# A change to a kernel

A Trainium2 kernel in raw Bass. Each change is traced through the code before it is run; then its result is given, and at the end why.

## The inputs

From the reference program:

~~~python
kernel_name = 'mk_macaron_d1_jaxref_r4_c60d41'
~~~

The reference program's inputs, by name, type and shape:

~~~text
L0_attn_x: float32 [16, 512, 256]
L0_attn_Wq: float32 [256, 256]
L0_attn_bq: float32 [256]
L0_attn_Wk: float32 [256, 256]
L0_attn_bk: float32 [256]
L0_attn_Wv: float32 [256, 256]
L0_attn_bv: float32 [256]
L0_attn_W0: float32 [256, 256]
L0_attn_b0: float32 [256]
L0_ffn_W_base: float32 [256, 256]
L0_ffn_b_base: float32 [256]
L0_ffn_W_enc: float32 [8, 256, 64]
L0_ffn_b_enc: float32 [8, 64]
L0_ffn_W_dec: float32 [8, 64, 256]
L0_ffn_b_dec: float32 [8, 256]
L0_ffn_W_down: float32 [8, 256, 64]
L0_ffn_b_down: float32 [8, 64]
L0_ffn_W_up: float32 [8, 64, 256]
L0_ffn_b_up: float32 [8, 256]
L0_ffn_connected_idx: int32 [8]
~~~

## The kernel

This version passes the check below. Parts that the changes do not touch are left out, as marked.

~~~python
from contextlib import ExitStack
import numpy as np
import concourse.bass as bass
from concourse import mybir
F32 = mybir.dt.float32
BF16 = mybir.dt.bfloat16
I32 = mybir.dt.int32
ALU = mybir.AluOpType
ACT = mybir.ActivationFunctionType
AX = mybir.AxisListType
B, S, D = 16, 512, 256
H, HD = 16, 16
N, R = 8, 64
T = S // 128
C = D // 128
G = H // 4
NP = N // 2
EPS = 1e-5
SCALE = 1.0 / 4.0
BLOCKS = 6
KB = BLOCKS * HD
# ... lines 22 to 28 stand in the diff
    d = np.arange(D)
    cos = np.cos(ang)[:, d // 2].T.reshape(C, 128, S)
# ... lines 31 to 37 stand in the diff
        self.number, self.odd = number, odd % 2
    def __add__(self, d):
        return Batch(self.number + d, self.odd + d)
    def __sub__(self, d):
# ... lines 42 to 47 stand in the diff
    def at(self, b, event):
        value = (b.number * self.per + event + 1) * self.unit
        return self.sem, max(value, 0) if isinstance(value, int) else value
QK = (("qk", 0, (15, 1)), ("ro1", 0, (16, 0)), ("ro2", 0, (17, 0)), ("ro3", 0, (18, 0)),
      ("ro1", 1, (17, 0)), ("ro2", 1, (18, 1)), ("ro3", 1, (19, 1)),
      ("qk", 2, (19, 0)), ("ro1", 2, (19, 1)), ("ro2", 2, (20, 1)), ("ro3", 2, (21, 1)),
      ("qk", 3, (20, 0)), ("ro1", 3, (20, 1)), ("ro2", 3, (22, 0)), ("ro3", 3, (23, 0)))
def schedule(do, i, now, old, new, load):
    p, n = i - 1, i + 1
    def step(name, *args):
        if name in do:
            do[name](*args)
    def dense(s, half):
        at = (s, half)
        if new and at == (16, 0): step("qk", n, 1)
        if now and half == 0 and s in (4, 8, 12, 16): step("mt", i, s // 4 - 1)
        if old:
            if at == (0, 0): step("op", p, 0)
            if at == (5, 0): step("tr", p, 1, 0)
            if at == (5, 1): step("tr", p, 1, 1)
            if at == (6, 0): step("en", p, 1, 0)
            if at == (7, 0): step("en", p, 1, 1)
            if at == (8, 1): step("en", p, 1, 2)
            if at == (9, 0): step("en", p, 1, 3)
            if at == (10, 0): step("zs", p, 1)
            for k, when in ((0, (13, 0)), (1, (14, 0)), (2, (16, 1)), (3, (17, 0))):
                if at == when:
                    step("gr", p, 1, k, 0)
                    step("gr", p, 1, k, 1)
# ... lines 77 to 122 left out
        if now:
# ... lines 124 to 126 left out
            if at == (22, 1):
                step("nt", i, 2)
                step("nt", i, 3)
        if old:
            if at == (22, 0): step("up", p, 1, 0)
            if at == (22, 1):
                step("up", p, 1, 1)
                step("store", p)
        if load:
            if at == (12, 1): step("load", i + 2)
            if at == (17, 0): step("st", i + 2, 0, 0)
            if at == (17, 1):
                step("st", i + 2, 0, 1)
                step("rs", i + 2, 0)
            if at == (18, 1):
                step("lx", i + 2, 0, 0)
                step("lx", i + 2, 0, 1)
        if at == (23, 0) and new:
            step("va", n, 0)
            step("va", n, 1)
        if at == (23, 1):
            if now: step("ot", i)
            if load:
                step("tr", i + 2, 0, 0)
                step("tr", i + 2, 0, 1)
    for s in range(24):
        for half in (0, 1):
            if now:
                if 5 <= s < 21: step("s2", i, s - 5, half)
                if s < 16: step("s1", i, s, half)
# ... lines 157 to 172 stand in the diff
    with engine.Fori(0, trips) as k:
        one(2, k * 2 + 2, 0)
        one(3, k * 2 + 3, 1)
    for i in range(2 + 2 * trips, B + 1):
        known(i)
def macaron(nc, x_in, Wq, bq, Wk, bk, Wv, bv, W0, b0, W_base, b_base, W_enc, b_enc, W_dec, b_dec, W_down, b_down,
            W_up, b_up, connected_idx, const, out):
    with ExitStack() as ctx:
        def sb(name, shape, dt=F32):
            return ctx.enter_context(nc.sbuf_tensor(name, shape, dt))
        def sem(name):
            return ctx.enter_context(nc.semaphore(name))
        def sig(name, per, unit=1):
            return Signal(sem(name), per, unit)
        w_q, w_k, w_v, w_0, w_b = (sb(n, [128, C, D]) for n in ("w_q", "w_k", "w_v", "w_0", "w_b"))
        w_e = sb("w_e", [128, C, N, R])
        wd_all = sb("wd_all", [128, C, N, R])
        wu_all = sb("wu_all", [R + 1, N, D])
        gram_w = sb("gram_w", [128, NP, GT])
        bqk = sb("bqk", [128, 2, C])
        bd_t = sb("bd_t", [R, N])
        bd_sum = sb("bd_sum", [128, N])
        bdec = sb("bdec", [128, C, N])
        bv_bc, b0_bc = sb("bv_bc", [128, D]), sb("b0_bc", [128, D])
        be3 = sb("be3", [3, N * R], BF16)
        ones3 = sb("ones3", [3, 128], BF16)
        ones = sb("ones", [128, 128])
        cst = sb("cst", [128, sum(CONST.values())])
        ident_b = sb("ident_b", [128, 128], BF16)
        cidx = sb("cidx", [128, N])
        power = sb("power", [128, T, 1])
# ... lines 204 to 207 left out
        ident = v["ident"]
        xin = sb("xin", [128, T, D])
        x1 = [sb(f"x1_{o}", [128, T, D]) for o in range(2)]
        x2 = sb("x2", [128, T, D])
        xn = [sb(f"xn{s}", [128, T, D + 1 if s < 2 else D]) for s in range(2)]
        xn.append(sb("xn2", [128, T, D]))
        xT = [sb(f"xT{s}", [128, C, S]) for s in range(3)]
        stats, mv, rs = ([sb(f"{n}{s}", [128, T, w]) for s in range(3)] for n, w in (("st", 6), ("mv", 2), ("rs", 1)))
        h = [sb(f"h{f}", [128, T, N * R]) for f in range(2)]
        sx, sxx = ([sb(f"{n}{f}", [128, C]) for f in range(2)] for n in ("sx", "sxx"))
        r = [sb(f"r{f}", [128, NP]) for f in range(2)]
        z = [sb(f"z{f}", [128, N]) for f in range(2)]
        loss = [sb(f"loss{f}", [128, N]) for f in range(2)]
        tiny = [sb(f"tiny{f}", [128, 4]) for f in range(2)]
        key = [sb(f"key{f}", [128, 2, N]) for f in range(2)]
        adapter = [sb(f"adapter{f}", [128, 1], I32) for f in range(2)]
        zt = [sb(f"zt{f}", [128, C, N]) for f in range(2)]
        wd = [sb(f"wd{f}", [128, C, R]) for f in range(2)]
        wu = [sb(f"wu{f}", [R + 1, D]) for f in range(2)]
        bdn = [sb(f"bdn{f}", [R, 1]) for f in range(2)]
        mid = [sb(f"mid{f}", [R + 1, S]) for f in range(2)]
        qb = [sb(f"qb{k}", [128, S]) for k in range(2)]
        qs = [sb(f"qs{k}", [128, S]) for k in range(2)]
        parts = [sb(f"parts{k}", [128, 3, S], BF16) for k in range(2)]
        stack = [[sb(f"stack{o}{a}", [KB + 2, H, S], BF16) for a in range(2)] for o in range(2)]
        va = sb("va", [128, T, H, 32])
# ... lines 234 to 236 left out
        pr = sb("pr", [128, 2, 4, S])
        raw = sb("raw", [128, G, S])
        rz = sb("rz", [128, 2, H])
        on = xn[2]
        oT = xT[2]
        scratch = [[nc.dram_tensor(f"scratch{o}{k}", [8, HD, 3, S], BF16, kind="Internal").ap() for k in range(4)]
                   for o in range(2)]
# ... lines 244 to 249 stand in the diff
        gr_full = [sig(f"gr_full{f}", NP) for f in range(2)]
        cost_full = [sig(f"cost_full{f}", 1) for f in range(2)]
        dn_full = [sig(f"dn_full{f}", 1) for f in range(2)]
# ... lines 253 to 262 left out
        rs_done = [sig(f"rs_done{s}", 1) for s in range(3)]
# ... lines 264 to 266 left out
        h_done = [sig(f"h_done{f}", T) for f in range(2)]
        r_done = [sig(f"r_done{f}", NP) for f in range(2)]
# ... lines 269 to 271 left out
        pick = [sig(f"pick{f}", 6) for f in range(2)]
        sel = [sig(f"sel{f}", 3) for f in range(2)]
        mid_done = [sig(f"mid_done{f}", 1) for f in range(2)]
        up_done = [sig(f"up_done{f}", 2) for f in range(2)]
# ... lines 276 to 297 left out
        raw_done = sig("raw_done", G)
        rz_done = sig("rz_done", T)
        on_done = sig("on_done", T)
# ... lines 301 to 346 stand in the diff
            def maxima(b, g):
                sp.wait_ge(*mT_done.at(b, g))
                for n in range(2):
                    sp.dma_start(stack[b.odd][0][KB + n:KB + n + 1, 4 * g:4 * g + 4, :].rearrange("p a (t k) -> p (a t) k", k=128),
                                 mT[16 * n:16 * n + 16, g % 2, :]).then_inc(mq_done[g % 2].sem, 16)
            def stack_up(b, k):
                sp.wait_ge(*lo_done.at(b, k))
                sp.wait_ge(*ex_done.at(b - 2, H * T - 1))
                sp.dma_start(scratch[b.odd][k].rearrange("h d a n -> (h d) a n"), parts[k % 2][:]).then_inc(put_done[k].sem, 16)
                sp.wait_ge(*put_done[k].at(b, 0))
                for j, part in enumerate((Q_PARTS, K_PARTS)[k % 2]):
                    sp.dma_start(stack[b.odd][k % 2][HD * j:HD * j + HD, 8 * (k // 2):8 * (k // 2) + 8, :],
                                 scratch[b.odd][k][:, :, part, :].rearrange("h d n -> d h n")).then_inc(stacked[k].sem, 16)
            walk(sp, dict(load=load, store=store, mt=maxima, ro3=stack_up))
# ... lines 361 to 383 stand in the diff
                    pe.wait_ge(*stacked[2 * (hd // 8) + 1].at(b, 0))
                for t in range(2 * half, 2 * half + 2):
                    pe.wait_ge(*mx_done.at(b, T * hd + t - 2))
                    pe.matmul(bank1[:, t % 2, :], stack[b.odd][0][0:KB, hd, 128 * t:128 * t + 128],
                              stack[b.odd][1][0:KB, hd, :], start=True, stop=True).then_inc(s1_full.sem, 1)
            def s2(b, n, half):
# ... lines 390 to 392 left out
                for a in range(2 * half, 2 * half + 2):
                    pe.wait_ge(*ex_done.at(b, 4 * n + a - 2))
                    pe.matmul(bank2[:, a % 2, :], stack[b.odd][1][:, 4 * g + a, 128 * t:128 * t + 128],
                              stack[b.odd][0][:, 4 * g + a, :], start=True, stop=True).then_inc(s2_full.sem, 1)
            def pv(b, n):
# ... lines 398 to 403 left out
                for a in range(4):
                    last = pe.matmul(bank_o[32 * a:32 * a + 32, :], va[:, t, 4 * g + a, :], pr[:, n % 2, a, :],
                                     start=(t == 0), stop=(t == T - 1))
                last.then_inc(pv_done.sem, 1)
            def maxima(b, g):
                bank = late
                if g == 0:
                    pe.wait_ge(*x2_done.at(b - 1, 1))
                elif g == 1:
                    pe.wait_ge(*h_done[1].at(b - 1, 1))
                elif g == 2:
                    pe.wait_ge(*h_done[1].at(b - 1, T - 1))
                else:
                    pe.wait_ge(*r_done[1].at(b - 1, 1))
                pe.wait_ge(*mxl_done.at(b, g))
# ... lines 419 to 440 stand in the diff
                for c in range(C):
                    last = pe.matmul(bank, xT[f][:, c, 128 * t:128 * t + 128], w_e[:, c].rearrange("p n r -> p (n r)"),
# ... lines 443 to 455 stand in the diff
                    pe.matmul(bank[:, 0:D + 1], h[f][:, t, 128 * p:128 * p + 128], xn[f][:, t, :],
                              start=(t == 0), stop=(t == T - 1), skip_group_check=True)
                    for e in range(2):
                        hh = h[f][:, t, 128 * p + R * e:128 * p + R * e + R]
                        last = pe.matmul(bank[R * e:R * e + R, D + 1:GT], hh, hh, start=False, stop=(t == T - 1),
                                         skip_group_check=True)
# ... lines 462 to 482 stand in the diff
                    o = bank[:, D * (t % 2):D * (t % 2) + D]
                    for c in range(C):
                        pe.matmul(o, xT[f][:, c, 128 * t:128 * t + 128], w_b[:, c, :], start=(c == 0), stop=False)
                    if t == 0 and f == 0:
                        pe.wait_ge(*mid_done[f].at(b, 0))
                    last = pe.matmul(o, mid[f][:, 128 * t:128 * t + 128], wu[f][:], start=False, stop=True)
                last.then_inc(up_full[f].sem, 1)
            def project(b, k):
                bank = early[k % 2]
                if k == 0:
                    pe.wait_ge(*xT_done[2].at(b, C - 1))
                elif k >= 2:
                    pe.wait_ge(*qb_done.at(b, k - 2))
                w, m = (w_q, w_k)[k % 2], k // 2
                for c in range(C):
                    last = pe.matmul(bank, w[:, c, 128 * m:128 * m + 128], xT[2][:, c, :], start=(c == 0), stop=(c == C - 1))
                last.then_inc(qk_full.sem, 1)
            def values(b, half):
                bank = early[half]
                pe.wait_ge(*qb_done.at(b, 2 + half))
                pe.wait_ge(*on_done.at(b - 1, 2 + half))
                for t in range(2 * half, 2 * half + 2):
                    for c in range(C):
                        last = pe.matmul(bank[:, D * (t % 2):D * (t % 2) + D], xT[2][:, c, 128 * t:128 * t + 128],
                                         w_v[:, c, :], start=(c == 0), stop=(c == C - 1))
                last.then_inc(va_full.sem, 1)
            def natural(b, t):
                bank = early[t % 2]
                if t >= 2:
                    pe.wait_ge(*on_done.at(b, t - 2))
                elif not final(b):
# ... lines 514 to 516 left out
                for g in range(G):
                    last = pe.transpose(bank[:, 128 * g:128 * g + 128], raw[:, g, 128 * t:128 * t + 128], ident)
                last.then_inc(nt_full.sem, 1)
            def out_transposed(b):
                for c in range(C):
                    bank = early[c]
                    pe.wait_ge(*on_done.at(b, T - 1))
                    if not final(b):
                        pe.wait_ge(*va_done.at(b + 1, c))
                    for t in range(T):
                        last = pe.transpose(bank[:, 128 * t:128 * t + 128], on[:, t, 128 * c:128 * c + 128], ident)
                    last.then_inc(ot_full.sem, 1)
            def out_project(b, half):
                bank = late
                pe.wait_ge(*(x2_done.at(b, 0) if half else up_done[1].at(b - 1, 1)))
                if half == 0:
                    pe.wait_ge(*oT_done.at(b, C - 1))
                for t in range(2 * half, 2 * half + 2):
                    for c in range(C):
# ... lines 536 to 546 stand in the diff
                for a in range(2 * half, 2 * half + 2):
                    act.wait_ge(*s2_full.at(b, 4 * n + a))
                    act.activation(pr[:, n % 2, a, :], bank2[:, a % 2, :], ACT.Exp, scale=SCALE).then_inc(ex_done.sem, 1)
            def pv(b, n):
# ... lines 551 to 556 left out
            def maxima(b, g):
                bank = late
                act.wait_ge(*mt_full.at(b, g))
                act.wait_ge(*mq_done[g % 2].at(b, g // 2 - 1))
                act.copy(mT[:, g % 2, :], bank[0:32, 0:64].bitcast(BF16)).then_inc(mT_done.sem, 1)
            def transposed(b, s, c):
                if s < 2:
# ... lines 564 to 570 stand in the diff
                else:
                    if c == 0:
                        act.wait_ge(*x2_done.at(b - 2, 1))
                    act.wait_ge(*tr_full[s].at(b, c))
                    act.copy(xT[s][:, c, :], early[c]).then_inc(xT_done[s].sem, 1)
# ... lines 576 to 586 stand in the diff
            def project(b, k):
# ... lines 588 to 593 stand in the diff
                act.wait_ge(*(put_done[k - 2].at(b, 0) if k >= 2 else put_done[k + 2].at(b - 1, 0)))
                act.wait_ge(*rope_done.at(b, k))
                act.copy(parts[k % 2][:, 0, :], qb[k % 2][:]).then_inc(hi_done.sem, 1)
            def middle(b, k):
                act.wait_ge(*rest_done.at(b, k))
                act.copy(parts[k % 2][:, 1, :], qb[k % 2][:]).then_inc(mi_done.sem, 1)
            def out_transposed(b):
                for c in range(C):
                    if c == 0:
# ... lines 603 to 610 stand in the diff
            def link(ins):
# ... lines 612 to 657 stand in the diff
                    dve.wait_ge(*s1_full.at(b, T * hd + t))
                    dve.tensor_reduce(mx[:, hd // 4 % 2, e:e + 1], bank1[:, t % 2, :], AX.X, ALU.max).then_inc(mx_done.sem, 1)
            def split_maxima(b, g):
# ... lines 661 to 664 left out
                dve.tensor_tensor(mx2[:, g % 2, 1, :], mx[:, g % 2, :], mx2[:, g % 2, 0, :], ALU.subtract)\
                   .then_inc(mxl_done.sem, 1)
            def statistics(b, s, half):
                src = (xin, x2, x1[b.odd])[s]
                dve.wait_ge(*(x_loaded.at(b, 0), x2_done.at(b, half), up_done[0].at(b, half))[s])
                for t in range(2 * half, 2 * half + 2):
                    dve.bn_stats(stats[s][:, t, :], src[:, t, :]).then_inc(st_done[s].sem, 1)
# ... lines 672 to 675 left out
            def normalise(b, s, half):
                src = (xin, x2, x1[b.odd])[s]
                if half == 0:
                    if s == 2:
                        dve.wait_ge(*oT_done.at(b - 2, C - 1))
                    dve.wait_ge(*rs_done[s].at(b, 0))
                for t in range(2 * half, 2 * half + 2):
                    dve.tensor_scalar(xn[s][:, t, 0:D], src[:, t, :], mv[s][:, t, 0:1], rs[s][:, t, :],
                                      ALU.subtract, ALU.mult).then_inc(xn_done[s].sem, 1)
            def gram(b, f, p, part):
                if part == 0:
# ... lines 687 to 693 stand in the diff
                if p == NP - 1:
                    dve.wait_ge(*r_done[f].at(b, NP - 1))
# ... lines 696 to 702 stand in the diff
                step, t = pick[f], tiny[f]
                dve.wait_ge(*loss_done[f].at(b, 0))
                dve.tensor_reduce(t[:, 0:1], loss[f][:], AX.X, ALU.min).then_inc(step.sem, 1)
                dve.wait_ge(*step.at(b, 0))
                dve.scalar_tensor_tensor(out=key[f][:, 0, :], in0=loss[f][:], scalar=t[:, 0:1], in1=v["less"],
                                         op0=ALU.is_equal, op1=ALU.mult).then_inc(step.sem, 1)
                dve.wait_ge(*step.at(b, 1))
                dve.tensor_reduce(t[:, 1:2], key[f][:, 0, :], AX.X, ALU.min).then_inc(step.sem, 1)
                dve.wait_ge(*step.at(b, 2))
                dve.scalar_tensor_tensor(out=key[f][:, 1, :], in0=v["less"], scalar=t[:, 1:2], in1=cidx[:],
                                         op0=ALU.is_equal, op1=ALU.mult).then_inc(step.sem, 1)
                dve.wait_ge(*step.at(b, 3))
                dve.tensor_reduce(t[:, 2:3], key[f][:, 1, :], AX.X, ALU.add).then_inc(step.sem, 1)
# ... lines 716 to 722 stand in the diff
                dve.scalar_tensor_tensor(out=dst[:, q, :], in0=bank.rearrange("p (t d) -> p t d", d=D), scalar=0.5,
                                         in1=src[:, q, :], op0=ALU.mult, op1=ALU.add).then_inc(up_done[f].sem, 1)
            def values(b, half):
                if half == 0:
                    dve.wait_ge(*pv_done.at(b - 1, G * T - 1))
                bank = early[half]
                dve.wait_ge(*va_full.at(b, half))
                dve.tensor_tensor(va[:, 2 * half:2 * half + 2, :, 0:HD], bank.rearrange("p (t h d) -> p t h d", t=2, d=HD),
                                  bv_bc[:].rearrange("p (h d) -> p h d", d=HD).unsqueeze(1).to_broadcast([128, 2, H, HD]),
                                  ALU.add).then_inc(va_done.sem, 1)
            def swap(b, k):
# ... lines 734 to 737 left out
                dve.tensor_tensor(qs[k % 2][:], qs[k % 2][:], v["sin"][:, S * (k // 2):S * (k // 2) + S], ALU.mult).then_inc(sin_done.sem, 1)
            def low(b, k):
                dve.wait_ge(*mi_done.at(b, k))
                dve.tensor_tensor(parts[k % 2][:, 2, :], qb[k % 2][:], parts[k % 2][:, 1, :], ALU.subtract)\
                   .then_inc(lo_done.sem, 1)
            def natural(b, t):
# ... lines 744 to 746 left out
                rows = early[t % 2].rearrange("p (h e) -> p h e", e=32)
                dve.reciprocal(rz[:, t % 2, :], rows[:, :, HD]).then_inc(rz_done.sem, 1)
                dve.wait_ge(*rz_done.at(b, t))
                dve.tensor_tensor(on[:, t, :].rearrange("p (h d) -> p h d", d=HD), rows[:, :, 0:HD],
                                  rz[:, t % 2, :].unsqueeze(2).to_broadcast([128, H, HD]), ALU.mult).then_inc(on_done.sem, 1)
            def out_project(b, half):
                if half == 0:
                    dve.wait_ge(*stored.at(b - 1, 0))
                    dve.wait_ge(*b0_done.at(b, 0))
                bank = late
                dve.wait_ge(*op_full.at(b, half))
# ... lines 758 to 769 stand in the diff
                pool.tensor_scalar(rs[s][:], mv[s][:, :, 1:2], EPS, None, ALU.add).then_inc(eps_done[s].sem, 1)
                pool.wait_ge(*eps_done[s].at(b, 0))
                pool.tensor_tensor(rs[s][:], rs[s][:], power[:], ALU.pow).then_inc(rs_done[s].sem, 1)
            def bias_x1(b):
                pool.wait_ge(*xn_done[2].at(b, T - 1))
                x = x1[b.odd]
                pool.tensor_tensor(x[:], x[:], b0_bc[:].unsqueeze(1).to_broadcast([128, T, D]), ALU.add)\
                    .then_inc(b0_done.sem, 1)
            def rotate(b, k):
                q = qb[k % 2]
                pool.wait_ge(*sh_done.at(b, k))
                pool.tensor_tensor(q[:], q[:], v["cos"][:, S * (k // 2):S * (k // 2) + S], ALU.mult).then_inc(cos_done.sem, 1)
                pool.wait_ge(*cos_done.at(b, k))
                pool.wait_ge(*sin_done.at(b, k))
                pool.tensor_tensor(q[:], q[:], qs[k % 2][:], ALU.add).then_inc(rope_done.sem, 1)
            def rest(b, k):
                q = qb[k % 2]
                pool.wait_ge(*hi_done.at(b, k))
                pool.tensor_tensor(q[:], q[:], parts[k % 2][:, 0, :], ALU.subtract).then_inc(rest_done.sem, 1)
            def offsets(b, f):
                zs = z_step[f]
                pool.wait_ge(*loss_done[f].at(b - 1, 0))
                pool.wait_ge(*xT_done[f].at(b, C - 1))
                for c in range(C):
                    pool.sem_inc(passed, 1)
                    pool.tensor_scalar(zt[f][:, c, :], bdec[:, c, :], sx[f][:, c:c + 1], None, ALU.mult).then_inc(zs.sem, 1)
                pool.wait_ge(*zs.at(b, 1))
                pool.tensor_tensor(zt[f][:, 0, :], zt[f][:, 0, :], zt[f][:, 1, :], ALU.add).then_inc(zs.sem, 1)
                pool.wait_ge(*zs.at(b, 2))
                pool.tensor_tensor(zt[f][:, 0, :], zt[f][:, 0, :], bd_sum[:], ALU.add).then_inc(zs.sem, 1)
                pool.wait_ge(*zs.at(b, 3))
                pool.sem_inc(passed, 1)
# ... lines 802 to 807 stand in the diff
                n = pool.value_load(adapter[f][0:1, 0:1], min_val=0, max_val=N - 1)
                pool.tensor_copy(wd[f][:], wd_all[:, :, bass.ds(n, 1), :].rearrange("p c o r -> p c (o r)"))\
# ... lines 810 to 816 stand in the diff
def kernel(**inputs):
    import concourse.bacc as bacc
    from concourse.bass_utils import run_bass_kernel_spmd
    nc = bacc.Bacc("TRN2", target_bir_lowering=False, num_devices=1, dynamic_dma_scratch_size=1024)
    arrays, args = {}, []
    for name, a in [(n, inputs[n]) for n in _INS] + [("const", constants())]:
        a = np.ascontiguousarray(a)
        arrays[f"in_{name}_dram"] = a
        args.append(nc.dram_tensor(f"in_{name}_dram", a.shape, mybir.dt.from_np(a.dtype), kind="ExternalInput").ap())
    args.append(nc.dram_tensor("out_0_dram", (B, S, D), F32, kind="ExternalOutput").ap())
    macaron(nc, *args)
    r = run_bass_kernel_spmd(nc, [arrays], core_ids=[0])
    return r.results[0]["out_0_dram"]
~~~

## The check

Each version is built for the chip and then run in the instruction-level simulator with its race detector on. The run must end, and the outputs must be finite and agree with the reference within bounds. A version can fail by a data race, a semaphore race, a deadlock, NaN or inf, wrong values, a read of memory that it has not written, or a refusal by the build. The simulator fills memory that was never written with NaN and refuses most reads of bytes that still belong to an earlier tile. The race detector takes semaphore waits and drains, with what follows from them, as order. Queue order serves between TensorE's matmuls and transposes, except in the row-tile case below; on another engine it does not order a compute instruction's write after an earlier compute instruction's read, whatever the distance. It also counts as data races, when nothing orders them, two engines on one PSUM bank and 32-partition quadrant, reads included; two matmuls from different row tiles of one tiling mode into one bank and quadrant; and two Pool instructions in which different Q7 cores both read or both write the same 16 partitions, the cores being counted from each operand's start partition. A wait on an engine's compute instruction covers its earlier compute instructions. Most reads of SBUF or PSUM bytes last written under another tensor's name are refused, padding included.

## Change 1, to the kernel above

~~~diff
--- before.py
+++ after.py
@@ -22,7 +22,7 @@
 Q_PARTS = (0, 0, 1, 0, 2, 1)
 K_PARTS = (0, 1, 0, 2, 0, 1)
 GT = D + 1 + R
-CONST = dict(ident=128, cos=C * S, sin=C * S, half=N, less=N)
+CONST = dict(ident=128, half=N, less=N, cos=C * S, sin=C * S)
 def constants():
     inv = (np.float32(1.0) / np.float32(10000.0) ** (np.arange(0, D, 2, dtype=np.float32) / np.float32(D)))
     ang = np.arange(S, dtype=np.float32)[:, None] * inv.astype(np.float32)[None, :]
@@ -31,7 +31,7 @@
     sin = (np.sin(ang)[:, d // 2].T * np.where(d % 2, 1.0, -1.0)[:, None]).reshape(C, 128, S)
     n = np.arange(N)
     half = (np.arange(128)[:, None] // R == n[None, :] % 2)
-    rows = [np.eye(128), *cos, *sin, half, np.tile(n - N, (128, 1))]
+    rows = [np.eye(128), half, np.tile(n - N, (128, 1)), *cos, *sin]
     return np.concatenate([r.astype(np.float32) for r in rows], axis=1)
 class Batch:
     def __init__(self, number, odd):
@@ -42,6 +42,8 @@
         return self + (-d)
 def final(b):
     return isinstance(b.number, int) and b.number == B - 1
+def initial(b):
+    return isinstance(b.number, int) and b.number == 0
 class Signal:
     def __init__(self, sem, per, unit=1):
         self.sem, self.per, self.unit = sem, per, unit
@@ -157,16 +159,17 @@
                 if s in (3, 7, 11, 15) and half: step("ms", i, s // 4)
                 if 6 <= s < 22 and half == (s < 21): step("pv", i, s - 6)
             dense(s, half)
+def enter(do):
+    first = Batch(0, 0)
+    for name, args in (("load", ()), ("st", (0, 0)), ("st", (0, 1)), ("rs", (0,)), ("lx", (0, 0)), ("lx", (0, 1)),
+                       ("tr", (0, 0)), ("tr", (0, 1))):
+        if name in do:
+            do[name](first, *args)
 def walk(engine, do):
     def one(i, number, odd):
         schedule(do, Batch(number, odd), now=0 <= i < B, old=1 <= i <= B, new=i + 1 < B, load=i + 2 < B)
     def known(i):
         one(i, i, i)
-    first = Batch(0, 0)
-    for name, args in (("load", (first,)), ("st", (first, 0, 0)), ("st", (first, 0, 1)), ("rs", (first, 0)),
-                       ("lx", (first, 0, 0)), ("lx", (first, 0, 1)), ("tr", (first, 0, 0)), ("tr", (first, 0, 1))):
-        if name in do:
-            do[name](*args)
     for i in (-1, 0, 1):
         known(i)
     trips = (B - 4) // 2
@@ -244,6 +247,8 @@
         ps = ctx.enter_context(nc.psum_tensor("ps", [128, 8, 512], F32))
         bank1, bank2, bank_o = ps[:, 0:2, :], ps[:, 2:4, :], ps[:, 4, :]
         late, early = ps[:, 5, :], [ps[:, 6, :], ps[:, 7, :]]
+        def dense_bank(b, f, x):
+            return late if f == 1 and not final(b) else early[x % 2]
         op_full = sig("op_full", 2)
         tr_full = [sig(f"tr_full{s}", C) for s in range(3)]
         en_full = [sig(f"en_full{f}", T) for f in range(2)]
@@ -301,46 +306,55 @@
         oT_done = sig("oT_done", C)
         x2_done = sig("x2_done", 2)
         passed = sem("passed")
-        s_load = sem("s_load")
+        s_first = sem("s_first")
+        s_rest = sem("s_rest")
+        s_const = sem("s_const")
+        s_fill = sem("s_fill")
         s_row = sem("s_row")
         s_wt = sem("s_wt")
         s_v = sem("s_v")
         s_parts = sem("s_parts")
         s_dec = sem("s_dec")
         s_ready = sem("s_ready")
-        SP_LOADS = 25
+        FIRST_LOADS, REST_LOADS = 8, 18
         block = ctx.enter_context(nc.Block())
         @block.sync
         def _(sp):
-            def bring(dst, src):
-                sp.dma_start(dst, src).then_inc(s_load, 16)
-            with nc.allow_non_contiguous_dma(reason="small bias columns, once"):
-                bring(cst[:], const)
-                for w, a in ((w_q, Wq), (w_k, Wk), (w_v, Wv), (w_0, W0), (w_b, W_base)):
-                    bring(w[:], a.rearrange("(c p) n -> p c n", p=128))
-                for c in range(C):
-                    bring(w_e[:, c], W_enc[:, 128 * c:128 * c + 128, :].rearrange("n p r -> p n r"))
-                    bring(wd_all[:, c], W_down[:, 128 * c:128 * c + 128, :].rearrange("n p r -> p n r"))
-                    bring(bdec[:, c], b_dec[:, 128 * c:128 * c + 128].rearrange("n p -> p n"))
-                    bring(bqk[:, 0, c:c + 1], bq[128 * c:128 * c + 128].unsqueeze(1))
-                    bring(bqk[:, 1, c:c + 1], bk[128 * c:128 * c + 128].unsqueeze(1))
-                bring(wu_all[0:R], W_up.rearrange("n r d -> r n d"))
-                bring(wu_all[R:R + 1], b_up.unsqueeze(0))
-                bring(h[0][:, 0:2, :].rearrange("p a (b c) -> p (a b) c", c=D), W_dec.rearrange("(a b) r d -> (b r) a d", b=2))
-                bring(bd_t[:], b_down.rearrange("n r -> r n"))
-                bring(bv_bc[:], bv.partition_broadcast(128))
-                bring(b0_bc[:], b0.partition_broadcast(128))
-                bring(x2[R:R + 1, 0, :], b_base.unsqueeze(0))
-                bring(x1[0][0:1, 0:2, :], b_enc.rearrange("(o a) r -> o a r", o=1).rearrange("o (a b) r -> o a (b r)", a=2))
-                bring(cidx[:].bitcast(I32), connected_idx.partition_broadcast(128))
-            sp.wait_ge(s_parts, 1)
-            for n in range(3):
-                sp.dma_start(be3[n:n + 1, :], parts[0][0:1, n, :]).then_inc(s_row, 16)
             x_view = x_in.rearrange("b (t p) d -> b p t d", p=128)
             o_view = out.rearrange("b (t p) d -> b p t d", p=128)
             def load(b):
                 sp.wait_ge(*up_done[0].at(b - 1, 1))
                 sp.dma_start(xin[:], x_view[b.number]).then_inc(x_loaded.sem, 16)
+            def bring(signal, dst, src):
+                sp.dma_start(dst, src).then_inc(signal, 16)
+            enter(dict(load=load))
+            with nc.allow_non_contiguous_dma(reason="small bias columns, once"):
+                tables = CONST["ident"] + CONST["half"] + CONST["less"]
+                bring(s_first, cst[:, 0:tables], const[:, 0:tables])
+                bring(s_first, x1[0][0:1, 0:2, :],
+                      b_enc.rearrange("(o a) r -> o a r", o=1).rearrange("o (a b) r -> o a (b r)", a=2))
+                bring(s_first, cidx[:].bitcast(I32), connected_idx.partition_broadcast(128))
+                for c in range(C):
+                    bring(s_first, bdec[:, c], b_dec[:, 128 * c:128 * c + 128].rearrange("n p -> p n"))
+                bring(s_first, h[1][:, 0:2, :].rearrange("p a (b c) -> p (a b) c", c=D),
+                      W_dec.rearrange("(a b) r d -> (b r) a d", b=2))
+                for c in range(C):
+                    bring(s_first, w_e[:, c], W_enc[:, 128 * c:128 * c + 128, :].rearrange("n p r -> p n r"))
+                for c in range(C):
+                    bring(s_rest, wd_all[:, c], W_down[:, 128 * c:128 * c + 128, :].rearrange("n p r -> p n r"))
+                    bring(s_rest, bqk[:, 0, c:c + 1], bq[128 * c:128 * c + 128].unsqueeze(1))
+                    bring(s_rest, bqk[:, 1, c:c + 1], bk[128 * c:128 * c + 128].unsqueeze(1))
+                bring(s_rest, wu_all[0:R], W_up.rearrange("n r d -> r n d"))
+                bring(s_rest, wu_all[R:R + 1], b_up.unsqueeze(0))
+                bring(s_rest, x2[R:R + 1, 0, :], b_base.unsqueeze(0))
+                bring(s_rest, bd_t[:], b_down.rearrange("n r -> r n"))
+                for w, a in ((w_b, W_base), (w_q, Wq), (w_k, Wk)):
+                    bring(s_rest, w[:], a.rearrange("(c p) n -> p c n", p=128))
+                bring(s_rest, cst[:, tables:], const[:, tables:])
+                for w, a in ((w_v, Wv), (w_0, W0)):
+                    bring(s_rest, w[:], a.rearrange("(c p) n -> p c n", p=128))
+                bring(s_rest, bv_bc[:], bv.partition_broadcast(128))
+                bring(s_rest, b0_bc[:], b0.partition_broadcast(128))
             def store(b):
                 sp.wait_ge(*up_done[1].at(b, 1))
                 sp.dma_start(o_view[b.number], x2[:]).then_inc(stored.sem, 16)
@@ -361,23 +375,6 @@
             sp.wait_ge(*stored.at(Batch(B - 1, 1), 0))
         @block.tensor
         def _(pe):
-            pe.wait_ge(s_load, 16 * SP_LOADS)
-            w_dec = h[0][:, 0:2, :].rearrange("p a (b c) -> p (a b) c", c=D)
-            for p in range(NP):
-                for c in range(C):
-                    last = pe.transpose(ps[:, c, 128 * p:128 * p + 128], w_dec[:, p, 128 * c:128 * c + 128], ident)
-            last.then_inc(s_wt, 1)
-            pe.wait_ge(s_dec, 1)
-            for p in range(NP):
-                for c in range(C):
-                    w = h[1][:, c, 128 * p:128 * p + 128]
-                    last = pe.matmul(ps[:, 2 + p, 0:128], w, w, start=(c == 0), stop=(c == C - 1))
-                for c in range(C):
-                    w = h[1][:, c, 128 * p:128 * p + 128]
-                    last = pe.matmul(ps[:, 6, 8 * p:8 * p + N], w, bdec[:, c, :], start=(c == 0), stop=(c == C - 1))
-            last.then_inc(s_wt, 1)
-            pe.wait_ge(s_ready, 1)
-            pe.wait_ge(s_row, 48)
             def s1(b, hd, half):
                 if half == 0 and hd % 8 == 0:
                     pe.wait_ge(*stacked[2 * (hd // 8)].at(b, 0))
@@ -419,22 +416,23 @@
                 pe.transpose(bank[0:32, 0:64].bitcast(BF16), mx2[:, g % 2, :, :].rearrange("p a b -> p (a b)"),
                              ident_b[:]).then_inc(mt_full.sem, 1)
             def transposed(b, s, c):
-                bank = late if s == 1 else early[c]
+                bank = dense_bank(b, s, c)
                 pe.wait_ge(*xn_done[s].at(b, T - 1))
                 if s == 0:
                     pe.wait_ge(*va_done.at(b - 1, c))
                     pe.wait_ge(*oT_done.at(b - 2, c))
-                if s == 1 and c > 0:
+                if s == 1 and c > 0 and not final(b):
                     pe.wait_ge(*xT_done[1].at(b, c - 1))
                 for t in range(T):
                     last = pe.transpose(bank[:, 128 * t:128 * t + 128], xn[s][:, t, 128 * c:128 * c + 128], ident)
                 last.then_inc(tr_full[s].sem, 1)
             def encode(b, f, t):
-                bank = late if f else early[t % 2]
+                bank = dense_bank(b, f, t)
+                late_f = f and not final(b)
                 if t == 0:
                     pe.wait_ge(*xT_done[f].at(b, C - 1))
-                elif f or t >= 2:
-                    pe.wait_ge(*h_done[f].at(b, t - (1 if f else 2)))
+                elif late_f or t >= 2:
+                    pe.wait_ge(*h_done[f].at(b, t - (1 if late_f else 2)))
                 if f and t == 2 and not final(b):
                     pe.wait_ge(*mT_done.at(b + 1, 1))
                 pe.matmul(bank, ones3[:], be3[:], start=True, stop=False)
@@ -443,13 +441,14 @@
                                      start=False, stop=(c == C - 1))
                 last.then_inc(en_full[f].sem, 1)
             def gram(b, f, p, part):
-                bank = late if f else early[p % 2]
+                bank = dense_bank(b, f, p)
+                late_f = f and not final(b)
                 if part == 1:
                     pass
                 elif p == 0:
                     pe.wait_ge(*h_done[f].at(b, T - 1))
-                elif f or p >= 2:
-                    pe.wait_ge(*r_done[f].at(b, p - (1 if f else 2)))
+                elif late_f or p >= 2:
+                    pe.wait_ge(*r_done[f].at(b, p - (1 if late_f else 2)))
                 if f and p == 2 and part == 0 and not final(b):
                     pe.wait_ge(*mT_done.at(b + 1, 3))
                 for t in range(2 * part, 2 * part + 2):
@@ -462,21 +461,24 @@
                 if part == 1:
                     last.then_inc(gr_full[f].sem, 1)
             def cost(b, f):
-                bank = late if f else early[0]
+                bank = dense_bank(b, f, 0)
                 pe.wait_ge(*z_step[f].at(b, 4))
                 pe.wait_ge(*zm_done[f].at(b, 0))
                 pe.matmul(bank[:, 0:N], ones[:], zt[f][:, 0, :], start=True, stop=False)
                 pe.matmul(bank[:, 0:N], ones[:], z[f][:], start=False, stop=True).then_inc(cost_full[f].sem, 1)
             def down(b, f):
-                bank = late if f else early[1]
+                bank = dense_bank(b, f, 1)
+                if initial(b):
+                    pe.wait_ge(s_rest, 16 * REST_LOADS)
+                    pe.wait_ge(s_fill, 5)
                 pe.wait_ge(*sel[f].at(b, 2))
                 for c in range(C):
                     last = pe.matmul(bank[0:R, :], wd[f][:, c, :], xT[f][:, c, :], start=(c == 0), stop=(c == C - 1))
                 last.then_inc(dn_full[f].sem, 1)
             def up(b, f, half):
-                bank = late if f else early[half]
+                bank = dense_bank(b, f, half)
                 if half == 1:
-                    pe.wait_ge(*(up_done[1].at(b, 0) if f else mid_done[0].at(b, 0)))
+                    pe.wait_ge(*(up_done[1].at(b, 0) if f and not final(b) else mid_done[f].at(b, 0)))
                 elif f:
                     pe.wait_ge(*mid_done[1].at(b, 0))
                 for t in range(2 * half, 2 * half + 2):
@@ -536,11 +538,31 @@
                         last = pe.matmul(bank[:, D * (t % 2):D * (t % 2) + D], oT[:, c, 128 * t:128 * t + 128],
                                          w_0[:, c, :], start=(c == 0), stop=(c == C - 1))
                 last.then_inc(op_full.sem, 1)
-            walk(pe, dict(s1=s1, s2=s2, pv=pv, mt=maxima, tr=transposed, en=encode, gr=gram, cost=cost, dn=down,
-                          up=up, qk=project, va=values, nt=natural, ot=out_transposed, op=out_project))
+            do = dict(s1=s1, s2=s2, pv=pv, mt=maxima, tr=transposed, en=encode, gr=gram, cost=cost, dn=down,
+                          up=up, qk=project, va=values, nt=natural, ot=out_transposed, op=out_project)
+            pe.wait_ge(s_first, 16 * FIRST_LOADS)
+            w_dec = h[1][:, 0:2, :].rearrange("p a (b c) -> p (a b) c", c=D)
+            for p in range(NP):
+                for c in range(C):
+                    last = pe.transpose(ps[:, c, 128 * p:128 * p + 128], w_dec[:, p, 128 * c:128 * c + 128], ident)
+            last.then_inc(s_wt, 1)
+            enter(do)
+            pe.wait_ge(s_dec, 1)
+            for p in range(NP):
+                for c in range(C):
+                    w = h[1][:, 2 + c, 128 * p:128 * p + 128]
+                    pe.matmul(ps[:, 2, 128 * p:128 * p + 128], w, w, start=(c == 0), stop=(c == C - 1))
+                for c in range(C):
+                    w = h[1][:, 2 + c, 128 * p:128 * p + 128]
+                    last = pe.matmul(ps[:, 3, 8 * p:8 * p + N], w, bdec[:, c, :], start=(c == 0), stop=(c == C - 1))
+            last.then_inc(s_wt, 1)
+            pe.wait_ge(s_row, 48)
+            walk(pe, do)
         @block.scalar
         def _(act):
-            act.wait_ge(s_ready, 1)
+            act.wait_ge(s_parts, 1)
+            for n in range(3):
+                act.dma_start(be3[n:n + 1, :], parts[0][0:1, n, :]).then_inc(s_row, 16)
             def s2(b, n, half):
                 if half == 0:
                     act.wait_ge(*pv_done.at(b, n - 2))
@@ -564,7 +586,7 @@
                     if c == 0:
                         act.wait_ge(*z_step[s].at(b - 1, 4))
                         act.wait_ge(*up_done[s].at(b - 1, 1))
-                    bank = late if s == 1 else early[c]
+                    bank = dense_bank(b, s, c)
                     act.wait_ge(*tr_full[s].at(b, c))
                     act.activation(xT[s][:, c, :], bank, ACT.Identity, accum_out=sx[s][:, c:c + 1])
                     act.activation(bank, bank, ACT.Square, accum_out=sxx[s][:, c:c + 1]).then_inc(xT_done[s].sem, 1)
@@ -576,11 +598,11 @@
             def encode(b, f, t):
                 if t == 0:
                     act.wait_ge(*r_done[f].at(b - 1, NP - 1))
-                bank = late if f else early[t % 2]
+                bank = dense_bank(b, f, t)
                 act.wait_ge(*en_full[f].at(b, t))
                 act.activation(h[f][:, t, :], bank, ACT.Relu).then_inc(h_done[f].sem, 1)
             def down(b, f):
-                bank = late if f else early[1]
+                bank = dense_bank(b, f, 1)
                 act.wait_ge(*dn_full[f].at(b, 0))
                 act.wait_ge(*sel[f].at(b, 1))
                 act.activation(mid[f][0:R, :], bank[0:R, :], ACT.Relu, bias=bdn[f][:, 0:1]).then_inc(mid_done[f].sem, 1)
@@ -588,6 +610,8 @@
                 bank = early[k % 2]
                 act.wait_ge(*qk_full.at(b, k))
                 act.wait_ge(*lo_done.at(b, k - 2))
+                if initial(b):
+                    act.wait_ge(s_rest, 16 * REST_LOADS)
                 act.activation(qb[k % 2][:], bank, ACT.Identity, bias=bqk[:, k % 2, k // 2:k // 2 + 1])\
                    .then_inc(qb_done.sem, 1)
             def high(b, k):
@@ -603,8 +627,10 @@
                         act.wait_ge(*va_done.at(b if final(b) else b + 1, 1))
                     act.wait_ge(*ot_full.at(b, c))
                     act.copy(oT[:, c, :], early[c]).then_inc(oT_done.sem, 1)
-            walk(act, dict(s2=s2, pv=pv, mt=maxima, tr=transposed, en=encode, dn=down, qk=project,
-                           ro2=high, ro3=middle, ot=out_transposed))
+            do = dict(s2=s2, pv=pv, mt=maxima, tr=transposed, en=encode, dn=down, qk=project,
+                           ro2=high, ro3=middle, ot=out_transposed)
+            enter(do)
+            walk(act, do)
         @block.vector
         def _(dve):
             steps = [0]
@@ -612,46 +638,6 @@
                 steps[0] += 1
                 ins.then_inc(s_v, 1)
                 dve.wait_ge(s_v, steps[0])
-            dve.wait_ge(s_load, 16 * SP_LOADS)
-            w_dec = h[0][:, 0:2, :].rearrange("p a (b c) -> p (a b) c", c=D)
-            be, be_rest = (x1[o][0:1, 0:2, :].rearrange("p a b -> p (a b)") for o in range(2))
-            dve.tensor_copy(parts[0][0:1, 0, :], be).then_inc(s_v, 1)
-            steps[0] += 1
-            dve.wait_ge(s_v, steps[0])
-            link(dve.tensor_tensor(be_rest, be, parts[0][0:1, 0, :], ALU.subtract))
-            link(dve.tensor_copy(parts[0][0:1, 1, :], be_rest))
-            dve.tensor_tensor(parts[0][0:1, 2, :], be_rest, parts[0][0:1, 1, :], ALU.subtract).then_inc(s_parts, 1)
-            link(dve.tensor_scalar(bdec[:], bdec[:], -2.0, None, ALU.mult))
-            sq = key[0]
-            link(dve.tensor_tensor(sq[:], bdec[:], bdec[:], ALU.mult))
-            link(dve.tensor_tensor(bd_sum[:], sq[:, 0, :], sq[:, 1, :], ALU.add))
-            link(dve.tensor_scalar(bd_sum[:], bd_sum[:], S / 4.0, None, ALU.mult))
-            link(dve.tensor_copy(z[0][:], cidx[:].bitcast(I32)))
-            link(dve.tensor_scalar(z[1][:], z[0][:], 0.0, float(N), ALU.is_lt, ALU.mult))
-            link(dve.tensor_tensor(z[0][:], z[0][:], z[1][:], ALU.add))
-            link(dve.tensor_scalar(cidx[:], z[0][:], 0.0, float(N - 1), ALU.max, ALU.min))
-            link(dve.tensor_tensor(wu_all[R:R + 1], wu_all[R:R + 1],
-                                   x2[R:R + 1, 0:1, :].to_broadcast([1, N, D]), ALU.add))
-            link(dve.tensor_copy(ident_b[:], ident))
-            link(dve.memset(ones[:], 1.0))
-            link(dve.memset(power[:], -0.5))
-            link(dve.memset(ones3[:], 1.0))
-            for o in range(2):
-                link(dve.memset(xn[o][:, :, D:D + 1], 1.0))
-                link(dve.memset(mid[o][R:R + 1, :], 1.0))
-                link(dve.memset(stack[o][1][KB:KB + 2, :, :], -1.0))
-            link(dve.memset(va[:, :, :, HD:2 * HD], 1.0))
-            link(dve.tensor_scalar(gram_w[:, :, 0:D], w_dec, -2.0, None, ALU.mult))
-            dve.wait_ge(s_wt, 1)
-            link(dve.tensor_copy(h[1][:, 0, :], ps[:, 0, :]))
-            dve.tensor_copy(h[1][:, 1, :], ps[:, 1, :]).then_inc(s_dec, 1)
-            dve.wait_ge(s_wt, 2)
-            for p in range(NP):
-                for e in range(2):
-                    q = slice(R * e, R * e + R)
-                    link(dve.tensor_scalar(gram_w[q, p, D:D + 1], ps[q, 6, 10 * p + e:10 * p + e + 1], -1.0, None, ALU.mult))
-                    link(dve.tensor_copy(gram_w[q, p, D + 1:GT], ps[q, 2 + p, R * e:R * e + R]))
-            dve.tensor_copy(power[:], power[:]).then_inc(s_ready, 1)
             def s1(b, hd, half):
                 for t in range(2 * half, 2 * half + 2):
                     e = T * (hd % 4) + t
@@ -687,7 +673,7 @@
                     return
                 if p == 0:
                     dve.wait_ge(*zm_done[f].at(b - 1, 0))
-                bank = late if f else early[p % 2]
+                bank = dense_bank(b, f, p)
                 dve.wait_ge(*gr_full[f].at(b, p))
                 dve.tensor_tensor_reduce(bank[:, 0:GT], bank[:, 0:GT], gram_w[:, p, :], 1.0, 0.0, ALU.mult, ALU.add,
                                          r[f][:, p:p + 1]).then_inc(r_done[f].sem, 1)
@@ -696,7 +682,7 @@
                     dve.tensor_tensor(z[f][:].rearrange("p (a e) -> p a e", e=2), r[f][:].unsqueeze(2).to_broadcast([128, NP, 2]),
                                       v["half"].rearrange("p (a e) -> p a e", e=2), ALU.mult).then_inc(zm_done[f].sem, 1)
             def cost(b, f):
-                bank = late if f else early[0]
+                bank = dense_bank(b, f, 0)
                 dve.wait_ge(*cost_full[f].at(b, 0))
                 dve.tensor_copy(loss[f][:], bank[:, 0:N]).then_inc(loss_done[f].sem, 1)
             def choose(b, f):
@@ -716,7 +702,7 @@
                 dve.wait_ge(*step.at(b, 4))
                 dve.tensor_copy(adapter[f][:], t[:, 2:3]).then_inc(step.sem, 1)
             def up(b, f, half):
-                bank = late if f else early[half]
+                bank = dense_bank(b, f, half)
                 dve.wait_ge(*up_full[f].at(b, half))
                 src, dst = ((xin, x1[b.odd]), (x2, x2))[f]
                 q = slice(2 * half, 2 * half + 2)
@@ -758,12 +744,50 @@
                 q = slice(2 * half, 2 * half + 2)
                 dve.tensor_tensor(x2[:, q, :], bank.rearrange("p (t d) -> p t d", d=D), x1[b.odd][:, q, :], ALU.add)\
                    .then_inc(x2_done.sem, 1)
-            walk(dve, dict(s1=s1, ms=split_maxima, st=statistics, lx=normalise, gr=gram, cost=cost, pick=choose, up=up, va=values,
+            do = dict(s1=s1, ms=split_maxima, st=statistics, lx=normalise, gr=gram, cost=cost, pick=choose, up=up, va=values,
                            ro1=swap, ro3=low, nt=natural,
-                           op=out_project))
+                           op=out_project)
+            dve.memset(power[:], -0.5).then_inc(s_const, 1)
+            link(dve.memset(ones[:], 1.0))
+            link(dve.memset(ones3[:], 1.0))
+            for o in range(2):
+                link(dve.memset(xn[o][:, :, D:D + 1], 1.0))
+            dve.wait_ge(s_first, 16 * FIRST_LOADS)
+            w_dec = h[1][:, 0:2, :].rearrange("p a (b c) -> p (a b) c", c=D)
+            be, be_rest = (x1[o][0:1, 0:2, :].rearrange("p a b -> p (a b)") for o in range(2))
+            link(dve.tensor_copy(parts[0][0:1, 0, :], be))
+            link(dve.tensor_tensor(be_rest, be, parts[0][0:1, 0, :], ALU.subtract))
+            link(dve.tensor_copy(parts[0][0:1, 1, :], be_rest))
+            dve.tensor_tensor(parts[0][0:1, 2, :], be_rest, parts[0][0:1, 1, :], ALU.subtract).then_inc(s_parts, 1)
+            link(dve.tensor_copy(ident_b[:], ident))
+            enter(do)
+            link(dve.tensor_scalar(bdec[:], bdec[:], -2.0, None, ALU.mult))
+            sq = key[0]
+            link(dve.tensor_tensor(sq[:], bdec[:], bdec[:], ALU.mult))
+            link(dve.tensor_tensor(bd_sum[:], sq[:, 0, :], sq[:, 1, :], ALU.add))
+            link(dve.tensor_scalar(bd_sum[:], bd_sum[:], S / 4.0, None, ALU.mult))
+            dve.wait_ge(s_wt, 1)
+            link(dve.tensor_copy(h[1][:, 2, :], ps[:, 0, :]))
+            dve.tensor_copy(h[1][:, 3, :], ps[:, 1, :]).then_inc(s_dec, 1)
+            link(dve.tensor_copy(z[0][:], cidx[:].bitcast(I32)))
+            link(dve.tensor_scalar(z[1][:], z[0][:], 0.0, float(N), ALU.is_lt, ALU.mult))
+            link(dve.tensor_tensor(z[0][:], z[0][:], z[1][:], ALU.add))
+            link(dve.tensor_scalar(cidx[:], z[0][:], 0.0, float(N - 1), ALU.max, ALU.min))
+            link(dve.tensor_scalar(gram_w[:, :, 0:D], w_dec, -2.0, None, ALU.mult))
+            dve.wait_ge(s_wt, 2)
+            for p in range(NP):
+                for e in range(2):
+                    q = slice(R * e, R * e + R)
+                    dve.tensor_scalar(gram_w[q, p, D:D + 1], ps[q, 3, 10 * p + e:10 * p + e + 1], -1.0, None, ALU.mult)
+                    dve.tensor_copy(gram_w[q, p, D + 1:GT], ps[q, 2, 128 * p + R * e:128 * p + R * e + R])
+            link(dve.tensor_copy(power[:], power[:]))
+            dve.tensor_copy(power[:], power[:]).then_inc(s_ready, 1)
+            dve.wait_ge(s_rest, 16 * REST_LOADS)
+            dve.tensor_tensor(wu_all[R:R + 1], wu_all[R:R + 1],
+                              x2[R:R + 1, 0:1, :].to_broadcast([1, N, D]), ALU.add).then_inc(s_ready, 1)
+            walk(dve, do)
         @block.gpsimd
         def _(pool):
-            pool.wait_ge(s_ready, 1)
             def deviations(b, s):
                 pool.wait_ge(*mv_done[s].at(b, T - 1))
                 pool.sem_inc(passed, 1)
@@ -802,6 +826,8 @@
                 pool.tensor_scalar(zt[f][:, 0, :], zt[f][:, 0, :], sxx[f][:, 0:1], sxx[f][:, 1:2], ALU.add, ALU.add)\
                     .then_inc(zs.sem, 1)
             def choose(b, f):
+                if initial(b):
+                    pool.wait_ge(s_ready, 2)
                 pool.wait_ge(*pick[f].at(b, 5))
                 pool.wait_ge(*up_done[f].at(b - 1, 1))
                 pool.sem_inc(passed, 1)
@@ -810,7 +836,19 @@
                     .then_inc(sel[f].sem, 1)
                 pool.tensor_copy(bdn[f][:], bd_t[:, bass.ds(n, 1)]).then_inc(sel[f].sem, 1)
                 pool.tensor_copy(wu[f][:], wu_all[:, bass.ds(n, 1), :].rearrange("p o d -> p (o d)")).then_inc(sel[f].sem, 1)
-            walk(pool, dict(rs=deviations, b0=bias_x1, ro1=rotate, ro2=rest, zs=offsets, pick=choose))
+            do = dict(rs=deviations, b0=bias_x1, ro1=rotate, ro2=rest, zs=offsets, pick=choose)
+            pool.wait_ge(s_const, 1)
+            enter(do)
+            pool.wait_ge(*rs_done[0].at(Batch(0, 0), 0))
+            for o in range(2):
+                pool.memset(mid[o][R:R + 1, :], 1.0).then_inc(s_fill, 1)
+                pool.wait_ge(s_fill, 2 * o + 1)
+                pool.memset(stack[o][1][KB:KB + 2, :, :], -1.0).then_inc(s_fill, 1)
+                pool.wait_ge(s_fill, 2 * o + 2)
+            pool.memset(va[:, :, :, HD:2 * HD], 1.0).then_inc(s_fill, 1)
+            pool.wait_ge(s_fill, 5)
+            pool.wait_ge(s_ready, 1)
+            walk(pool, do)
 _INS = ["L0_attn_x", "L0_attn_Wq", "L0_attn_bq", "L0_attn_Wk", "L0_attn_bk", "L0_attn_Wv", "L0_attn_bv", "L0_attn_W0",
         "L0_attn_b0", "L0_ffn_W_base", "L0_ffn_b_base", "L0_ffn_W_enc", "L0_ffn_b_enc", "L0_ffn_W_dec", "L0_ffn_b_dec",
         "L0_ffn_W_down", "L0_ffn_b_down", "L0_ffn_W_up", "L0_ffn_b_up", "L0_ffn_connected_idx"]
~~~

### Trace

1. Hunks in order.
- `CONST` and `rows`: both reordered to ident, half, less, cos, sin.
- `initial` added. `enter` split out of `walk` and called by each engine.
- `dense_bank`: f = 1 of the final batch moves from bank 5 (`late`) to banks 6 and 7 (`early`).
- `s_load` becomes `s_first` (8 loads) and `s_rest` (18). New: `s_const`, `s_fill`.
- SP: x load first, W_dec goes to `h[1]`, the be3 copies move to ACT.
- PE: setup around `enter`, products in banks 2 and 3. Waits on `s_rest` and `s_fill` in `down`, on `s_row` before `walk`. The `s_ready` wait is gone.
- ACT: `s_parts`, three DMAs, `enter`. `project` waits on `s_rest`.
- DVE: setup reordered, several memsets removed, two `s_ready` increments.
- Pool: `s_const`, `enter`, five memsets, `s_ready` 1, and `s_ready` 2 in `choose`.

2. Constants. `tables` = 128 + 8 + 8 = 144. `rows` has widths 128, 8, 8, 2·512, 2·512, the same order as `CONST`. The code building `v` is left out. The first DMA covers ident, half and less; the second covers cos and sin. The two are disjoint, so a PE read of ident during the second is no conflict.

3. Do the counts fit? First: cst, x1, cidx, 2 of bdec, h[1], 2 of w_e = 8. Rest: 6 in the C loop, wu_all twice (8), x2 (9), bd_t (10), w_b, w_q, w_k (13), cst (14), w_v, w_0 (16), bv_bc, b0_bc (18). Each wait is for the full sum, so concurrent DMAs on one semaphore are harmless here: as the Trainium skill's DMA page has it, only the full increments mean that all data landed.

4. Can the start deadlock? `load` waits on `up_done[0].at(-1,1)`: (−2+1+1) = 0. DVE passes `s_first`, raises `s_parts`, then does statistics of batch 0, and its `lx` waits for `rs_done[0]`. Pool needs `s_const` (the first DVE memset) and `mv_done`. PE transposes W_dec, raises `s_wt` to 1, then waits for `xn_done[0]`. ACT waits for `s_parts`, issues its DMAs, then waits for `tr_full[0]`. DVE then takes `s_wt` 1 and raises `s_dec`, PE takes it and raises `s_wt` to 2. Nothing points back, so the chain runs through.

5. Setup in PSUM. Transposes fill banks 0 and 1; batch 0's go to 6 and 7, where ACT reads. DVE copies banks 0 and 1 into `h[1][:, 2, :]` and `[:, 3, :]`; PE reads `h[1][:, 2 + c, 128 * p:...]`. Products go to bank 2 at 128p and bank 3 at 8p. DVE reads bank 3 at 10p+e = 8p+(2p+e), adapter 2p+e, and bank 2 at 128p+64e; for p = 3, e = 1 these are 31 and 448..511. Each new `start=True` clears bits only, and each group is complete before the next opens in its bank, so values remain. DVE reads after `s_wt` 2 while PE goes on in banks 6 and 7. No bank is shared.

6. `h[1]` as scratch: ACT's `encode` f = 1 overwrites it. PE's reads come before `en_full[1]` in its queue, and DVE's read into `gram_w` is linked, before the DVE work that makes x2 for that encode. Ordered. `h[0]`, which batch 0 needs first, is now untouched by setup.

7. PE lost its `s_ready` wait; what did that cover? `ones3` is linked before `s_parts`, and PE waits for `s_row` 48, which follows ACT's `s_parts` wait. `be3` comes by the same semaphore. `w_e` is in `s_first`. `ones` precedes any `zm_done`. The ones columns of xn precede `xn_done`. `w_b`, `w_q`, `w_k`, `w_v`, `w_0` are first read after `down(0, 0)`, which waits for `s_rest`. `mid` row 64, stack rows 96 and 97 and the second half of `va` wait there for `s_fill` 5, before `up`, `s2` and `pv`.

8. ACT lost it too. `bqk` is guarded in `project`. ACT's later write of `parts[0]` against the be3 DMA read: `s_row` → PE → `en_full` → ACT. Closed.

9. `power`: DVE sets it, Pool reads it after `s_const`, DVE rewrites it later. Could that write race with Pool's read? DVE's `enter` runs `lx`, which waits for `rs_done[0].at(b, 0)`, raised by the very instruction that reads `power`. The next Pool use is behind `s_ready` 1, raised by the second copy, after the linked first. The same increment covers `bdec` and `bd_sum` for `offsets`. The wu_all increment is later on the same engine, so `s_ready` 1 is not met early.

10. Pool's memsets start at partitions 64, 96, 64, 96 and 0. The GPSIMD page of the Trainium skill says consecutive Pool instructions are no barrier between the cores; here a wait stands after every one (1 to 5), and `rs_done[0]` before the first. DVE's `values` writes columns 0:HD of `va`, Pool HD:2HD, so no byte overlaps.

11. Pool's reads of wd_all, bd_t, wu_all: `choose(0)` waits for `s_ready` 2, which DVE raises after `s_rest`. `cos` and `b0_bc` in Pool come after that choose. DVE's own `sin`, `bv_bc` follow its `s_rest` wait.

12. Unlinked DVE instructions. The wu_all add reads x2 row 64, and `out_project` writes x2 on DVE much later; queue order would not serve. But Pool's `s_ready` 2 → `sel` → PE → `op_full` → DVE gives the order. The gram_w writes are disjoint and the linked power copy after them covers them before `gram` reads. The last `parts` subtraction is covered by the linked `ident_b` copy.

13. Final batch, b = 15, i = 16, banks 6 and 7. Batch 15's `ot` ended with ACT copies from both; `out_project` half 0 waits for `oT_done` C−1, so `tr` c = 0 and c = 1 may both write without the dropped wait. `encode` t = 0 waits for `xT_done` C−1, t = 2, 3 for `h_done` t−2. `gram` p = 0 waits for `h_done` 3, p = 2, 3 for `r_done` p−2. `cost` in bank 6 follows `zm_done`, after r_done 3. `down` in bank 7 follows `sel`, thus every gram read. `up` half 0 in bank 6 follows the loss copy through `sel`; half 1 in bank 7 waits for `mid_done[1]`, ACT's read of that bank. ACT and DVE pick the same index (t, c, p, 0, 1, half). Do PE and readers agree on `final`? Batch 15 as p occurs only at i = 16, a known int, so yes. Nothing else uses early there: `now`, `new` and `load` are all false.

14. Weighing. No fault came out. The riskiest new access is the final batch's f = 1 in the early banks, closed by `pe.wait_ge(*oT_done.at(b, C - 1))` and the two-apart waits; next is the rewrite of `power`, closed by the wait on `rs_done[0]`. The left-out lines (the build of `v`, parts of the schedule) leave a small doubt. The forecast is a pass.

Verdict before the run: it passes the check (chance of passing: 88 in 100).

### Result

The version passed the check.

## Why change 1 passed

A near version failed with a data race:

~~~text
RaceCondition: Serialization hazard (Pool instruction with Q7 core 4 writing SBUF partitions 64-79 then Pool instruction with Q7 core 0 writing SBUF partitions 64-79): the earlier instruction is Pool instruction #7 and engine Pool is only synchronized with Pool instructions through #6 when the current instruction issues; two Q7 cores both reading, or both writing, the same 16 SBUF partitions at the same time can corrupt data and hang the Pool engine (seen on trn2 hardware). Make the Pool engine wait for the earlier instruction's completion before it issues the current one.
Earlier instruction:
[cut]
~~~

From that version to this one:

~~~diff
--- before.py
+++ after.py
@@ -471,5 +471,5 @@
                 if initial(b):
                     pe.wait_ge(s_rest, 16 * REST_LOADS)
-                    pe.wait_ge(s_fill, 1)
+                    pe.wait_ge(s_fill, 5)
                 pe.wait_ge(*sel[f].at(b, 2))
                 for c in range(C):
@@ -840,9 +840,12 @@
             pool.wait_ge(s_const, 1)
             enter(do)
+            pool.wait_ge(*rs_done[0].at(Batch(0, 0), 0))
             for o in range(2):
-                pool.memset(mid[o][R:R + 1, :], 1.0)
-            for o in range(2):
-                pool.memset(stack[o][1][KB:KB + 2, :, :], -1.0)
+                pool.memset(mid[o][R:R + 1, :], 1.0).then_inc(s_fill, 1)
+                pool.wait_ge(s_fill, 2 * o + 1)
+                pool.memset(stack[o][1][KB:KB + 2, :, :], -1.0).then_inc(s_fill, 1)
+                pool.wait_ge(s_fill, 2 * o + 2)
             pool.memset(va[:, :, :, HD:2 * HD], 1.0).then_inc(s_fill, 1)
+            pool.wait_ge(s_fill, 5)
             pool.wait_ge(s_ready, 1)
             walk(pool, do)
~~~

The tight place is Pool's entry. `enter(do)` ends with `deviations`, whose `pow` writes `rs[s]` on all 128 partitions from partition 0, so Q7 core 4 writes 64-79. The next instruction is the memset of `mid[0][R:R + 1, :]`, which starts at partition 64, so the cores, counted from there, put core 0 on it.

The near version had no wait between the two. Its message names that pattern: core 4, then core 0, on partitions 64-79, with Pool synchronized only through #6. Likely #7 is the `pow`, since `pool.wait_ge(*eps_done[s].at(b, 0))` already covers the add before it. The message does not print the pair.

`pool.wait_ge(*rs_done[0].at(Batch(0, 0), 0))` makes Pool wait for that `pow`. The later waits on `s_fill` (1 to 5) do the same after each memset, whose starts are 64, 96, 64, 96 and 0. Which of the four gaps between those five memsets would also have been reported without its wait is not run.

The deciding rule comes from the check and the message: two Q7 cores must not write the same 16 partitions with nothing waiting between. The GPSIMD page of the Trainium skill adds that consecutive Pool instructions are not a barrier between the cores.

The trace in hindsight. The forecast was right. Step 10 decided it: it listed the starts "64, 96, 64, 96 and 0" and found `rs_done[0]` before the first memset and a wait after each, which is exactly what the near version lacked. It did not name the `pow` as the partner, and step 14 ranked the final batch's banks and `power` as riskier, while the run that failed points to step 10's place.

Step 2 rested on the left-out code building `v`. Steps 7 and 11 took the order after `down` and `choose` from a partly left-out schedule, and step 13's "Nothing else uses early there" rests on it too. The pass settles these for the simulator, not for the chip.

To carry over. When memsets move to Pool, count the Q7 cores from each operand's start partition and look for a completion wait between neighbours with different starts, including the last Pool instruction before the moved block.
